# A change to a kernel

A Trainium2 kernel in raw Bass. Each change is traced through the code before it is run; then its result is given, and at the end why.

## The inputs

From the reference program:

~~~python
kernel_name = 'mk_adaln_ffn_d4_seqx_r8_b45e89'
~~~

The reference program's inputs, by name, type and shape:

~~~text
x: float32 [4, 256, 256]
fside_BxSxS_0: float32 [4, 256, 256]
cond_512: float32 [4, 64]
L0_cond_w: float32 [256]
L0_cond_u: float32 [256]
L0_ffn_gate_w: float32 [32, 256]
L0_ffn_gate_bias: float32 [32]
L0_ffn_fc1_w: float32 [128, 256]
L0_ffn_fc2_w: float32 [256, 128]
L0_ffn_w1: float32 [32, 128, 128]
L0_ffn_w2: float32 [32, 128, 128]
L0_ffn_shared_up_w: float32 [512, 256]
L0_ffn_shared_down_w: float32 [256, 512]
L1_cond_w: float32 [256]
L1_cond_u: float32 [256]
L1_ffn_W1: float32 [1024, 256]
L1_ffn_B1: float32 [1024]
L1_ffn_W2: float32 [256, 1024]
L1_ffn_B2: float32 [256]
L2_cond_w: float32 [256]
L2_cond_u: float32 [256]
L2_ffn_gate_weight: float32 [8, 256]
L2_ffn_gate_up_proj: float32 [8, 1024, 256]
L2_ffn_down_proj: float32 [8, 256, 512]
L3_cond_w: float32 [256]
L3_cond_u: float32 [256]
L3_ffn_w1: float32 [1024, 256]
L3_ffn_w2: float32 [1024, 256]
L3_ffn_w3: float32 [256, 1024]
~~~

## The kernel

This version passes the check below. Parts that the changes do not touch are left out, as marked.

~~~python
from contextlib import ExitStack
import concourse.bass as bass
from concourse import mybir
F32 = mybir.dt.float32
F32R = mybir.dt.float32r
BF16 = mybir.dt.bfloat16
I32 = mybir.dt.int32
ALU = mybir.AluOpType
ACT = mybir.ActivationFunctionType
AX = mybir.AxisListType
P = 128
B, S, C = 4, 256, 256
TOK = B * S
NT = TOK // P
KC = C // P
NBLK = B * KC
# ... lines 17 to 20 left out
EG = E0 // G0
SH = 512
HID = 1024
E2, I2 = 8, 512
TOP2 = 2
NB = (TOP2 * TOK + E2 * (P - 1)) // P
NBW = 24
RING = 3
ROUND = 12582912.0
Q = 127.0
ROUTED_SCALE = 2.5
# ... lines 32 to 38 stand in the diff
    with ExitStack() as ctx:
        sems = {}
        def sem(name):
            if name not in sems:
                sems[name] = ctx.enter_context(nc.semaphore(name))
            return sems[name]
        cursor = [-(-nc.sbuf_base // 32) * 32]
        def sb(name, shape, dt=F32):
            size = 2 if dt == BF16 else 4
            for n in shape[1:]:
                size *= n
            t = nc.alloc_sbuf_tensor_at(name, shape, dt, offset=cursor[0])
            cursor[0] += -(-size // 32) * 32
            return t
        ident = sb("ident", [P, P])
        x = sb("x", [P, NT, C])
        kT = sb("kT", [P, NBLK, S])
        ekk = sb("ekk", [P, NBLK, 2, S])
# ... lines 57 to 63 stand in the diff
        cThi = sb("cThi", [P, KC, TOK], F32R)
        cTlo = sb("cTlo", [P, KC, TOK], F32R)
# ... lines 66 to 68 left out
        euk3 = sb("euk3", [P, NBLK, S])
        assert cursor[0] <= after_turned
        cursor[0] = after_turned
        b1bc = sb("b1bc", [P, HID])
        b2bc = sb("b2bc", [P, C])
# ... lines 74 to 82 left out
        low8 = sb("low8", [P, E2, E2])
        cw0 = sb("cw0", [P, NT, E0])
        cw2 = sb("cw2", [P, NT, E2])
        st = sb("st", [P, 12, NT])
        pt = sb("pt", [P, 8, 2])
        ws = sb("ws", [P, 24])
        mk = sb("mk", [P, NT + 2, E2], BF16)
        below = sb("below", [P, P], BF16)
        every = sb("every", [P, P], BF16)
        lane = sb("lane", [P, P], BF16)
        slab = sb("slab", [P, NBW])
# ... lines 94 to 99 stand in the diff
        sm_raw = sb("sm_raw", [P, KC, E0 + LAT + SH])
        sm_hi = sb("sm_hi", [P, KC, E0 + LAT + SH], F32R)
        sm_lo = sb("sm_lo", [P, KC, E0 + LAT + SH], F32R)
        downw = sb("downw", [P, SH // P, C])
        fc2w = sb("fc2w", [P, C])
# ... lines 105 to 119 left out
        gu = sb("gu", [P, RING, KC, 2 * I2])
        dn = sb("dn", [P, RING, I2 // P, C])
        region2 = cursor[0]
        cursor[0] = region
        gy = sb("gy", [P, B, 2, 2, C])
# ... lines 125 to 130 left out
        slab_of = sb("slab_of", [P, 2 * NT, NBW], BF16)
        slab_val = sb("slab_val", [P, 2 * NT, 2 * NBW], BF16)
        r2c = sb("r2c", [P, 2, NT, E2 * E2])
# ... lines 134 to 137 left out
        qf = sb("qf", [P, 2, C])
        qT = sb("qT", [P, 2, KC, P], BF16)
        xp = sb("xp", [P, 2, HID])
        gl = sb("gl", [P, 3, HID])
        q2T = sb("q2T", [P, 2, HID // P, P], BF16)
        junk = sb("junk", [P, HID])
        cursor[0] = max(cursor[0], slot_end)
        xb = sb("xb", [P, RING, C])
        yb = sb("yb", [P, 2, C])
        rtraw = sb("rtraw", [P, KC, E2])
        lgs = sb("lgs", [P, NT, E2])
        r2 = sb("r2", [P, 10, NT, E2])
        slots = sb("slots", [P, 5, 2, NT])
        nblk = sb("nblk", [P, 6, E2])
        owner = sb("owner", [P, NBW, E2])
        owner_f = sb("owner_f", [P, 2, NBW])
        owner_i = sb("owner_i", [P, NBW], I32)
        row_f = sb("row_f", [P, 4, NBW])
        row_i = sb("row_i", [P, NBW], I32)
        dest_i = sb("dest_i", [P, NBW], I32)
# ... lines 158 to 161 left out
        q1raw = sb("q1raw", [P, KC, HID])
        q2raw = sb("q2raw", [P, HID // P, C])
        q1w = sb("q1w", [P, KC, HID], BF16)
        q2w = sb("q2w", [P, HID // P, C], BF16)
        cursor[0] = region3
        traw = sb("traw", [P, KC * HID])
        tw = sb("tw", [P, 3, KC * HID], BF16)
        assert max(cursor[0], region3 + 24 * 1024) <= nc.sbuf_usable_end
        bank = [ctx.enter_context(nc.psum_tensor(f"bank{i}", [P, 512], F32)) for i in range(8)]
        def one(ap, spec, **kw):
            return ap.rearrange(spec, **kw)
        DONE = [NBLK, 3 * NBLK, 3 * NBLK, 4 * NBLK]
# ... lines 174 to 178 left out
            return bank[(2, 3, 5, 6)[n % 4]]
        def cond2_bank(b):
# ... lines 181 to 186 stand in the diff
            return bank[(4, 7)[half]][:, 0:2 * P]
        def down_bank(v):
# ... lines 189 to 191 left out
        def _(sp):
            for b in range(B):
                sp.dma_start(kT[:, 2 * b:2 * b + 2, :], kt_d[:, 2 * b:2 * b + 2, :]).then_inc(sem(f"kT_in{b}"), 16)
                if b == 0:
                    for dst, src in ((te, te_d), (wl, w_d), (ul, u_d)):
                        sp.dma_start(dst[:], src).then_inc(sem("small_in"), 16)
                if b < 2:
                    sp.dma_start(x[:, TH * b:TH * b + TH, :], x_d[:, TH * b:TH * b + TH, :]).then_inc(sem(f"x_in{b}"), 16)
            sp.dma_start(sm_raw[:], sm_d).then_inc(sem("sm_in"), 16)
            sp.dma_start(gbias[:], gbias_d).then_inc(sem("l0_in"), 16)
            sp.dma_start(downw[:], down_d).then_inc(sem("l0_in"), 16)
            sp.dma_start(fc2w[:], fc2_d).then_inc(sem("l0_in"), 16)
            for dst, src in ((q1raw, q1_d), (q2raw, q2_d)):
                sp.dma_start(dst[:], src).then_inc(sem("q_in"), 16)
            for dst, src in ((b1bc, q1b_d), (b2bc, q2b_d)):
                sp.dma_start(dst[:], src).then_inc(sem("qb_in"), 16)
            def expert_weights(i, o):
                eg = 2 * i + o
                wait(sp, sem("w1_split"), eg - 1)
                sp.dma_start(w1raw[:, o, :], w1_d[:, eg, :]).then_inc(sem(f"w1_in{o}"), 16)
                wait(sp, sem("y_done"), 8 * eg - 8)
# ... lines 213 to 219 stand in the diff
            sp.dma_start(rtraw[:], rt_d).then_inc(sem("rt_in"), 16)
            for b in range(B):
                sp.wait_ge(sem("cond_ready"), 8 + b + 1)
                sp.dma_start(cond_d.rearrange("(t p) c -> p t c", p=P)[:, 2 * b:2 * b + 2, :],
                             cond[:, 2 * b:2 * b + 2, :]).then_inc(sem("cond_out"), 16)
            def ternary_in(m):
                if m == 0:
                    sp.wait_ge(sem("x2_ready"), NT)
                wait(sp, sem("t_quant"), m)
                sp.dma_start(traw[:], (t1_d, t2_d, t3_d)[m]).then_inc(sem("t_in"), 16)
            def block_weights(b):
                e = sp.value_load(owner_i[0:1, b:b + 1], min_val=0, max_val=E2 - 1)
                wait(sp, sem("up_done"), b - RING + 1)
                sp.dma_start(gu[:, b % RING, :, :], gu_d[bass.ds(e, 1), :, :, :].rearrange("o p k n -> p (o k) n")
                             ).then_inc(sem(f"gu_in{b % RING}"), 16)
                wait(sp, sem("d_done"), b - RING + 1)
                sp.dma_start(dn[:, b % RING, :, :], dn_d[bass.ds(e, 1), :, :, :].rearrange("o p k n -> p (o k) n")
# ... lines 237 to 242 stand in the diff
            sp.wait_ge(sem("y_out0"), 16 * ((NB + 1) // 2))
            sp.wait_ge(sem("y_out1"), 16 * (NB // 2))
            for b in range(B):
                for k in range(2):
                    rows_k = y_d[k * TOK + 2 * P * b:k * TOK + 2 * P * b + 2 * P, :]
                    sp.dma_start(gy[:, b, k, :, :], rows_k.rearrange("(t p) c -> p t c", p=P)).then_inc(sem(f"gy_in{b}"), 16)
            for t in range(NT):
                sp.wait_ge(sem("x4_ready"), t + 1)
                sp.dma_start(out_d[:, t, :], x[:, t, :]).then_inc(sem("out_done"), 16)
            sp.wait_ge(sem("out_done"), 16 * NT)
        @block.gpsimd
# ... lines 254 to 261 stand in the diff
            pool.memset(bw[:], 0.0).then_inc(sem("bw_zero"), 1)
# ... lines 263 to 268 stand in the diff
                               pattern=[[-1, P]], channel_multiplier=1).then_inc(sem("ident_ready"), 1)
            for low, n in ((low4, G0), (low8, E2)):
                pool.affine_select(out=low[:], in_=low[:], compare_op=ALU.is_gt, fill=0.0, base=0,
# ... lines 272 to 278 stand in the diff
                pool.iota(slab[:], [[1, NBW]], base=0, channel_multiplier=0, **kw).then_inc(sem("route_consts"), 1)
                pool.iota(edge[:], [[P, E2]], base=0, channel_multiplier=0, **kw).then_inc(sem("route_consts"), 1)
                pool.iota(tile_no[:], [[1, 2 * NT]], base=0, channel_multiplier=0, **kw).then_inc(sem("route_consts"), 1)
                pool.iota(spare[:], [[P, NBW]], base=2 * TOK + 1, channel_multiplier=1, **kw).then_inc(sem("route_consts"), 1)
                pool.iota(lane1[:], [[0, 1]], base=1, channel_multiplier=1, **kw).then_inc(sem("route_consts"), 1)
            def wkv_sums(n, blk, p):
                wait_alone("eu_ready", n + 1)
                pool.tensor_tensor(eu[:, p, 0, :], eu[:, p, 1, :], kT[:, blk, :], ALU.mult).then_inc(sem("euv_ready"), 1)
                for d, part in ((1, "den"), (0, "num")):
                    wait_alone("scan_" + part, n + 1)
                    pool.tensor_tensor(fw[:, p, d, :], fw[:, p, d, :], bw[:, p, d, :], ALU.add).then_inc(sem("both_" + part), 1)
# ... lines 290 to 293 left out
            for n in range(NBLK):
                wkv_sums(n, n, n % 2)
            route_consts()
            def split_w1(i, o):
                eg = 2 * i + o
                wait_alone(f"w1_in{o}", 16 * (i + 1))
                wait_alone("z_ready", 8 * eg - 8)
                pool.tensor_scalar(w1hi[:, o, :], w1raw[:, o, :], 1.0, 0.0, ALU.mult, ALU.add).then_inc(sem("w1_high"), 1)
                wait_alone("w1_high", eg + 1)
# ... lines 303 to 306 left out
            def expert_steps(i, last):
                for o in range(4):
                    q = 4 * i + o
# ... lines 310 to 320 stand in the diff
                                           ).then_inc(sem("q_round"), 1)
                    if last and o < 2:
                        pool.wait_ge(sem("q_round"), o + 1)
# ... lines 324 to 330 stand in the diff
                p = t % 2
                pool.wait_ge(sem(known), t // TH + 1)
                wait(pool, sem(free), t - 1)
                pool.tensor_scalar(qf[:, p, :], cond[:, t, :], scale[:, t:t + 1], ROUND, ALU.mult, ALU.add
# ... lines 335 to 338 left out
            for t in range(NT):
                if t + 3 < NT:
# ... lines 341 to 350 stand in the diff
            def gather_block(b):
                wait(pool, sem("xbt_ready"), b - RING + 1)
                pool.indirect_dma_start(xb[:, b % RING, :], None, cond_d,
                                        bass.IndirectOffsetOnAxis(ap=row_i[:, b:b + 1], axis=0)
                                        ).then_inc(sem(f"xb_in{b % RING}"), 16)
            def scatter_block(b):
                pool.wait_ge(sem("y_ready"), b + 1)
                pool.indirect_dma_start(y_d, bass.IndirectOffsetOnAxis(ap=dest_i[:, b:b + 1], axis=0), yb[:, b % 2, :], None
                                        ).then_inc(sem(f"y_out{b % 2}"), 16)
            def late_value(i):
                n = 3 * NBLK + i
# ... lines 362 to 364 left out
            def late_sum(i, d, part):
                n, p = 3 * NBLK + i, i % 2
                pool.wait_ge(sem("scan_" + part), n + 1)
                pool.tensor_tensor(fw[:, p, d, :], fw[:, p, d, :], bw[:, p, d, :], ALU.add).then_inc(sem("both_" + part), 1)
# ... lines 369 to 375 left out
            pool.wait_ge(sem("routed"), ROUTED["rows"])
            pool.wait_ge(sem("cond_out"), 16 * B)
            for b in range(RING):
                gather_block(b)
            for b in range(NB):
                if b + RING < NB:
                    gather_block(b + RING)
                if b == 2:
                    pool.wait_ge(sem("routed"), ROUTED["dest"])
                if b >= 2:
                    scatter_block(b - 2)
                if b < 2 * NBLK:
# ... lines 388 to 395 stand in the diff
            scatter_block(NB - 1)
# ... lines 397 to 418 left out
            for t in range(NT):
# ... lines 420 to 427 left out
                pool.tensor_tensor(st[:, 1, t:t + 1], st[:, 0, t:t + 1], ws[:, 23:24], ALU.mult).then_inc(sem("h3_scale"), 1)
        @block.scalar
        def _(act):
# ... lines 431 to 433 left out
            act.activation(wl[:], wl[:], ACT.Exp, scale=-1.0).then_inc(sem("wl_ready"), 1)
            act.wait_ge(sem("wl_ready"), 2)
            act.wait_ge(sem("te_sum"), 1)
            act.activation(tfb[:, 1, :], tfb[:, 0, :], ACT.Exp, scale=-1.0).then_inc(sem("te_exp"), 1)
# ... lines 438 to 442 left out
            def side_exp(b):
                act.wait_ge(sem("kmin_ready"), b + 1)
                act.activation(ekk[:, 2 * b:2 * b + 2, 1, :], ekk[:, 2 * b:2 * b + 2, 1, :], ACT.Exp).then_inc(sem("ek_ready"), 1)
# ... lines 446 to 510 left out
            def relu_scaled(q, i, o, j):
                eg = 2 * i + o // 2
                t = TH * (o % 2) + j
                wait(act, sem("h0_ready"), 4 * q + j - 1)
                wait(act, sem("z_ready"), 4 * q + j + 1)
# ... lines 516 to 522 stand in the diff
                wait(act, sem("t_ready"), 4 * q + e + 1)
                act.activation(hT[:, e % 2, :], bank[6 + e % 2][:], ACT.Copy).then_inc(sem("hT_ready"), 1)
            def latent_copy(s):
                act.wait_ge(sem("y_done"), 8 * EG - 4 + 4 * s)
# ... lines 527 to 532 left out
            def expert_steps(i, last):
                for o in range(4):
# ... lines 535 to 544 left out
                    wkv_exp(NBLK + q, o % 2)
# ... lines 546 to 548 left out
                    hT_copy(q, 3)
                    if more2:
# ... lines 551 to 557 stand in the diff
            def l1_first(t):
                p = t % 2
                act.wait_ge(sem("q1t_ready"), t + 1)
                wait(act, sem("m1_ready"), t - 1)
                act.activation(qT[:, p, :, :], bank[4][:, 0:C], ACT.Copy, bias=-ROUND).then_inc(sem("q1T_ready"), 1)
# ... lines 563 to 567 left out
            def l1_quant(t):
                p = t % 2
                act.wait_ge(sem("q2_scale"), t + 1)
                act.activation(gl[:, p, :], gl[:, p, :], ACT.Copy, bias=ROUND, scale=pt[:, 2, p:p + 1]
# ... lines 572 to 603 left out
            act.wait_ge(sem("kup3_ready"), NBLK)
            act.activation(euk3[:], euk3[:], ACT.Exp).then_inc(sem("euk3_ready"), 1)
            act.wait_ge(sem("routed"), ROUTED["lsub"])
# ... lines 607 to 609 left out
                act.wait_ge(sem("xbt_ready"), b + 1)
# ... lines 611 to 646 left out
            def l3_first(t):
# ... lines 648 to 650 left out
                act.activation(qT[:, p, :, :], bank[4][:, 0:C], ACT.Copy, bias=-ROUND).then_inc(sem("q1T3_ready"), 1)
# ... lines 652 to 659 left out
            def l3_square(t):
# ... lines 661 to 664 left out
                act.activation(junk[:], gl[:, t % 3, :], ACT.Square, scale=HID ** -0.5, accum_out=pt[:, 4, p:p + 1]
# ... lines 666 to 676 left out
        def _(dve):
            count = [0]
            def chain(ins):
                count[0] += 1
                ins.then_inc(sem("dve_step"), 1)
                dve.wait_ge(sem("dve_step"), count[0])
            dve.wait_ge(sem("small_in"), 48)
            dve.tensor_reduce(tfb[:, 0, :], te[:], AX.X, ALU.add).then_inc(sem("te_sum"), 1)
            def side_exp(b):
                dve.wait_ge(sem(f"kT_in{b}"), 16)
                dve.tensor_scalar(ekk[:, 2 * b:2 * b + 2, 1, :], kT[:, 2 * b:2 * b + 2, :], 30.0, None, ALU.min
# ... lines 688 to 696 left out
            dve.tensor_tensor(dec[:], wl[:].rearrange("p l (o k) -> p l o k", o=1).to_broadcast(lbk),
                              per_b[:, 2, :, :, :].to_broadcast(lbk), ALU.mult)
            dve.tensor_copy(ubk[:], ul[:].rearrange("p l (o k) -> p l o k", o=1).to_broadcast(lbk))
            chain(dve.tensor_copy(gain[:], per_b[:, 3, 0, :, :].to_broadcast([P, B, KC])))
            side_exp(1)
            decf = dec[:].rearrange("p l b k -> p (l b k)")
# ... lines 703 to 717 stand in the diff
                    wait(dve, sem("G_ready"), n - 1)
                if part % 2 == 0:
# ... lines 720 to 729 stand in the diff
                dve.tensor_scalar(fw[:, p, 1, :], fw[:, p, 1, :], 1e-8, None, ALU.max).then_inc(sem("den_ready"), 1)
            def gain_reciprocal(n, p):
                wait(dve, sem("den_ready"), n + 1)
                dve.reciprocal(fw[:, p, 1, :], fw[:, p, 1, :]).then_inc(sem("rden_ready"), 1)
            def gain_out(n, l, blk, p):
                wait(dve, sem("sum_num"), n + 1)
                wait(dve, sem("rden_ready"), n + 1)
                dve.scalar_tensor_tensor(out=GT[:, l % 2, blk, :], in0=fw[:, p, 0, :], scalar=col(gf, blk),
                                         in1=fw[:, p, 1, :], op0=ALU.mult, op1=ALU.mult).then_inc(sem("G_ready"), 1)
            def wkv_gain(n, l, blk, p):
                gain_max(n, p)
                gain_reciprocal(n, p)
                gain_out(n, l, blk, p)
# ... lines 743 to 856 left out
            dve.tensor_tensor(cw0[:], r(10).rearrange("p (t e) -> p t e", e=E0),
                              rt[:, 11, 2 * NT:3 * NT].rearrange("p (t o) -> p t o", o=1).to_broadcast([P, NT, E0]),
# ... lines 859 to 861 left out
            def weight_max(m):
                if m == 0:
                    dve.wait_ge(sem("q_in"), 32)
                dve.tensor_reduce(ws[:, m:m + 1], (q1raw, q2raw)[m][:].rearrange("p k n -> p (k n)"), AX.X, ALU.max,
                                  apply_absolute_value=True).then_inc(sem("wmax_part"), 1)
            def weight_scale():
                dve.wait_ge(sem("wmax_ready"), 1)
                chain(dve.reciprocal(ws[:, 4:6], ws[:, 2:4]))
                dve.tensor_scalar(ws[:, 6:8], ws[:, 4:6], Q, None, ALU.mult).then_inc(sem("wscale_ready"), 1)
                dve.wait_ge(sem("wscale_ready"), 1)
                chain(dve.tensor_scalar(ws[:, 4:6], ws[:, 2:4], 1.0 / (Q * Q), None, ALU.mult))
# ... lines 873 to 887 left out
            def expert_steps(i, last):
                for o in range(4):
                    q = 4 * i + o
                    n, l, blk, p = NBLK + q, 1 + o % 2, 2 * i + o // 2, o % 2
                    wkv_kup(n, l, blk, p)
                    for j in range(4):
# ... lines 894 to 897 left out
                        wkv_scan(n, l, blk, p, j)
# ... lines 899 to 910 stand in the diff
                t = slice(TH * s, TH * s + TH)
                dve.wait_ge(sem("cond_ready"), 6 + 2 * s)
                chain(dve.tensor_reduce(st[:, 0, t], cond[:, t, :], AX.X, ALU.max, apply_absolute_value=True))
                chain(dve.reciprocal(st[:, 1, t], st[:, 0, t]))
                dve.tensor_scalar(st[:, 2, t], st[:, 1, t], Q, None, ALU.mult).then_inc(sem("row_scale"), 1)
                chain(dve.tensor_scalar(st[:, 3, t], st[:, 0, t], ws[:, 4:5], None, ALU.mult))
# ... lines 917 to 925 left out
            def l1_scales(t):
# ... lines 927 to 929 left out
                chain(dve.tensor_reduce(pt[:, 0, p:p + 1], gl[:, p, :], AX.X, ALU.max, apply_absolute_value=True))
                chain(dve.reciprocal(pt[:, 1, p:p + 1], pt[:, 0, p:p + 1]))
                dve.tensor_scalar(pt[:, 3, p:p + 1], pt[:, 0, p:p + 1], ws[:, 5:6], None, ALU.mult)
                dve.tensor_scalar(pt[:, 2, p:p + 1], pt[:, 1, p:p + 1], Q, None, ALU.mult).then_inc(sem("q2_scale"), 1)
            def l1_out(t):
                dve.wait_ge(sem("m2_ready"), t + 1)
                dve.wait_ge(sem("xb_ready"), t + 1)
                dve.scalar_tensor_tensor(out=x[:, t, :], in0=bank[7][:, 0:C], scalar=pt[:, 3, t % 2:t % 2 + 1],
# ... lines 938 to 942 left out
            for t in range(-3, NT + 1):
# ... lines 944 to 956 left out
                if t == 2:
                    wkv_gain(3 * NBLK - 1, 2, NBLK - 1, 1)
# ... lines 959 to 965 left out
            for i in range(NBLK):
                dve.tensor_scalar(euk3[:, i, :], kT[:, i, :], col(ubf, 3 * NBLK + i), 30.0, ALU.add, ALU.min
                                  ).then_inc(sem("kup3_ready"), 1)
# ... lines 969 to 975 stand in the diff
            ranks(lgs[:], low8, E2, sq[0], sq[1], r2[:, 5, :, :])
            dve.tensor_scalar(mk[:, 1:NT + 1, :], r2[:, 5, :, :], float(TOP2), None, ALU.is_lt).then_inc(sem("routed"), 1)
            chain(dve.tensor_reduce(r2[:, 0, :, 0:1], lgs[:], AX.X, ALU.max))
            dve.tensor_tensor(r2[:, 1, :, :], lgs[:], per_token(0), ALU.subtract).then_inc(sem("routed"), 1)
            place = bank[6][:, 0:NT * E2].rearrange("p (t e) -> p t e", e=E2)
            total = bank[6][:, NT * E2:(NT + 1) * E2]
            dve.wait_ge(sem("routed"), ROUTED["mk"])
            dve.wait_ge(sem("summed"), SUMMED["place"])
            steps = r2c[:, 0, 0, :].rearrange("p (e j) -> p e j", j=E2)
            chain(dve.tensor_tensor(steps, total.rearrange("p (e o) -> p e o", o=1).to_broadcast([P, E2, E2]),
# ... lines 986 to 991 stand in the diff
            chain(dve.tensor_tensor(r2[:, 7, :, :], r2[:, 6, :, :], mk[:, 1:NT + 1, :], ALU.mult))
            dve.tensor_reduce(slots[:, 0, 1, :], r2[:, 7, :, :], AX.X, ALU.max)
            chain(dve.tensor_reduce(slots[:, 1, 0, :], r2[:, 7, :, :], AX.X, ALU.add))
# ... lines 995 to 997 left out
            chain(dve.scalar_tensor_tensor(out=slots[:, 4, :, :], in0=slots[:, 3, :, :], scalar=-float(P), in1=slots[:, 0, :, :],
# ... lines 999 to 1001 left out
            wide = [P, 2 * NT, NBW]
            chain(dve.tensor_tensor(slab_of[:], slab[:].rearrange("p (o j) -> p o j", o=1).to_broadcast(wide),
                                    slab_no.rearrange("p (i o) -> p i o", o=1).to_broadcast(wide), ALU.is_equal))
            dve.tensor_scalar(slab_val[:, :, 0:NBW], slab_of[:], lane1[:, 0:1], None, ALU.mult)
            dve.tensor_tensor(slab_val[:, :, NBW:2 * NBW], slab_of[:],
# ... lines 1007 to 1017 stand in the diff
                                           op0=ALU.mult, op1=ALU.add))
            chain(dve.tensor_scalar(row_f[:, 2, :], row_f[:, 1, :], float(TOK), -float(TOK), ALU.is_ge, ALU.mult))
            dve.scalar_tensor_tensor(out=row_i[:], in0=row_f[:, 1, :], scalar=0.0, in1=row_f[:, 2, :],
                                     op0=ALU.max, op1=ALU.add).then_inc(sem("routed"), 1)
            chain(dve.scalar_tensor_tensor(out=row_f[:, 3, :], in0=row_f[:, 1, :], scalar=0.0, in1=spare[:],
                                           op0=ALU.is_lt, op1=ALU.mult))
            dve.tensor_tensor(dest_i[:], row_f[:, 1, :], row_f[:, 3, :], ALU.add).then_inc(sem("routed"), 1)
            def softmax():
                dve.wait_ge(sem("lexp_ready"), 1)
                chain(dve.tensor_reduce(r2[:, 2, :, 0:1], r2[:, 1, :, :], AX.X, ALU.add))
                chain(dve.reciprocal(r2[:, 3, :, 0:1], r2[:, 2, :, 0:1]))
                chain(dve.tensor_tensor(r2[:, 4, :, :], r2[:, 1, :, :], per_token(3), ALU.mult))
            def top2_weights():
                chain(dve.tensor_tensor(r2[:, 6, :, :], mk[:, 1:NT + 1, :], r2[:, 4, :, :], ALU.mult))
                chain(dve.tensor_reduce(r2[:, 8, :, 0:1], r2[:, 6, :, :], AX.X, ALU.add))
                chain(dve.reciprocal(r2[:, 9, :, 0:1], r2[:, 8, :, 0:1]))
                chain(dve.tensor_tensor(cw2[:], r2[:, 6, :, :], per_token(9), ALU.mult))
                high = slots[:, 0, 1, :].rearrange("p (t o) -> p t o", o=1).to_broadcast([P, NT, E2])
# ... lines 1036 to 1039 left out
                dve.tensor_reduce(cw2p[:, 0, :], r2[:, 2, :, :], AX.X, ALU.add)
                chain(dve.tensor_reduce(cw2p[:, 1, :], r2[:, 3, :, :], AX.X, ALU.add))
            def ternary_sum(m):
                dve.wait_ge(sem("t_in"), 16 * m + 16)
# ... lines 1044 to 1050 stand in the diff
                dve.wait_ge(sem("t_round"), m + 1)
                dve.tensor_scalar(traw[:], traw[:], ROUND + 1.0, ROUND - 1.0, ALU.min, ALU.max).then_inc(sem("t_clipped"), 1)
# ... lines 1053 to 1057 left out
            def late_scan(i, part):
                n, p, d = 3 * NBLK + i, i % 2, 1 - part // 2
                if part == 0:
                    dve.wait_ge(sem("G_ready"), n - 1)
                if part % 2 == 0:
                    dve.tensor_tensor_scan(fw[:, p, d, :], col(decf, n).to_broadcast([P, S]), ekk[:, i, d, :], 0.0, ALU.mult, ALU.add)
                else:
# ... lines 1065 to 1070 stand in the diff
                if b >= 2 and b <= 2 * NBLK and b % 2 == 0:
                    gain_max(3 * NBLK + b // 2 - 1, (b // 2 - 1) % 2)
                block_h(b)
                if b >= 2 and b <= 2 * NBLK and b % 2 == 0:
                    gain_reciprocal(3 * NBLK + b // 2 - 1, (b // 2 - 1) % 2)
                    gain_out(3 * NBLK + b // 2 - 1, 3, b // 2 - 1, (b // 2 - 1) % 2)
                if b == 0:
                    softmax()
                if b == 1:
# ... lines 1080 to 1087 stand in the diff
                for k in range(2):
                    if k:
# ... lines 1090 to 1097 left out
            def rms_max(s):
                t = slice(TH * s, TH * s + TH)
                dve.wait_ge(sem("cond_ready"), 14 + 2 * s)
                dve.tensor_reduce(st[:, 6, t], cond[:, t, :], AX.X, ALU.max, apply_absolute_value=True
                                  ).then_inc(sem("c3_max"), 1)
            def rms_scales(s):
# ... lines 1104 to 1106 left out
                dve.tensor_scalar(st[:, 9, t], st[:, 7, t], ws[:, 21:22], None, ALU.mult)
                dve.tensor_scalar(st[:, 10, t], st[:, 7, t], ws[:, 22:23], None, ALU.mult)
# ... lines 1109 to 1114 left out
            chain(dve.tensor_scalar(ws[:, 21:24], ws[:, 15:18], 1.0 / Q, None, ALU.mult))
# ... lines 1116 to 1158 left out
        def _(pe):
# ... lines 1160 to 1257 left out
            def expert_y(q, i, o, e):
                slot = o // 2
# ... lines 1260 to 1267 stand in the diff
            pe.wait_ge(sem("xl_low"), 2)
            for j in range(4):
# ... lines 1270 to 1297 left out
            def latent_out(s):
                if s == 0:
                    pe.wait_ge(sem("l0_in"), 48)
                    pe.wait_ge(sem("h0_ready"), 4 * 2 * EG)
                pe.wait_ge(sem("ylat_ready"), s + 1)
                for v in range(2 * s, 2 * s + 2):
                    for half in range(2):
                        t = 2 * (v % 2) + half
                        ins = pe.matmul(bank[v if v < 2 else 4 + v][:, half * C:half * C + C],
# ... lines 1307 to 1313 stand in the diff
            turn_gain(1, 2)
            pe.wait_ge(sem("x1_ready"), 3)
# ... lines 1316 to 1344 left out
            def second(t, tag, out_ready, weight):
                wait(pe, sem(out_ready), t)
                for c in range(8):
                    if c % 4 == 0:
                        pe.wait_ge(sem("q2T_ready" + tag), 2 * t + c // 4 + 1)
                    ins = pe.matmul(bank[7][:, 0:C], q2T[:, t % 2, c, :], weight(c), start=(c == 0), stop=(c == 7))
# ... lines 1351 to 1378 left out
            def logits(b):
                pe.wait_ge(sem("cT2_ready"), b + 1)
                for t in (2 * b, 2 * b + 1):
                    for k in range(KC):
                        ins = pe.matmul(bank[5][:, t * E2:t * E2 + E2], cT2[:, k, t * P:t * P + P], rtraw[:, k, :],
# ... lines 1384 to 1391 left out
            logits(1)
            turn_cond2(2)
# ... lines 1394 to 1400 stand in the diff
            for j in range(NT, 0, -1):
                ins = pe.matmul(bank[6][:, (j - 1) * E2:(NT + 1) * E2], every[:], marks[:, 0:(NT + 2 - j) * E2],
                                start=False, stop=(j == 1), skip_group_check=(j > 1))
            ins.then_inc(sem("summed"), 1)
            for i in range(2 * NT):
                pe.wait_ge(sem("lane_ready"), i + 1)
                if i == 0:
# ... lines 1408 to 1413 stand in the diff
                for k in range(KC):
                    ins = pe.transpose(xb_bank(b)[:, k * P:k * P + P], xb[:, b % RING, k * P:k * P + P], ident[:])
                ins.then_inc(sem("xbt_ready"), 1)
            def gate_up(b):
# ... lines 1418 to 1424 stand in the diff
                    ins.then_inc(sem("up_done" if up else "gate_done"), 1)
# ... lines 1426 to 1433 left out
            def block_down(b):
                pe.wait_ge(sem(f"dn_in{b % RING}"), 16 * (b // RING + 1))
                wait(pe, sem("y_ready"), b)
                for j in range(4):
                    if j % 2 == 0:
                        pe.wait_ge(sem("hT2_ready"), 2 * b + j // 2 + 1)
                    ins = pe.matmul(y_bank(b), hT2[:, b % 2, j, :], dn[:, b % RING, j, :], start=(j == 0), stop=(j == 3))
# ... lines 1441 to 1454 left out
            w_first = [lambda k, m=m, h=h: tw[:, m, HID * k + 512 * h:HID * k + 512 * h + 512]
                       for h in range(2) for m in range(2)]
            turn_rows(0, "3", "q13_ready")
            for t in range(-2, NT):
# ... lines 1459 to 1466 left out
                if t >= 0:
                    second(t, "3", "x4_ready", lambda c: tw[:, 2, C * c:C * c + C])
# ... lines 1469 to 1518 left out
~~~

## The check

Each version is built for the chip and then run in the instruction-level simulator with its race detector on. The run must end, and the outputs must be finite and agree with the reference within bounds. A version can fail by a data race, a semaphore race, a deadlock, NaN or inf, wrong values, a read of memory that it has not written, or a refusal by the build. The simulator fills memory that was never written with NaN and refuses most reads of bytes that still belong to an earlier tile.

## Change 1, to the kernel above

~~~diff
--- before.py
+++ after.py
@@ -32,7 +32,7 @@
 ROUTED = {"mk": 1, "lsub": 2, "owner": 3, "rows": 4, "dest": 5}
 SUMMED = {"logit": 1, "place": 2, "rows": 3}
 def wait(eng, sem, value):
-    if not isinstance(value, int) or value > 0:
+    if value > 0:
         eng.wait_ge(sem, value)
 def build(nc, x_d, kt_d, te_d, w_d, u_d, sm_d, gbias_d, down_d, fc2_d, w1_d, w2_d,
           q1_d, q1b_d, q2_d, q2b_d, rt_d, gu_d, dn_d, t1_d, t2_d, t3_d, cond_d, y_d, out_d):
@@ -57,7 +57,6 @@
         GT = sb("GT", [P, 2, NBLK, S])
         eu = sb("eu", [P, 2, 2, S])
         fw = sb("fw", [P, 2, 2, S])
-        ekb = sb("ekb", [P, 2, 2, S])
         bw = sb("bw", [P, 2, 2, S])
         cond = sb("cond", [P, NT, C])
         turned = cursor[0]
@@ -94,6 +93,7 @@
         edge = sb("edge", [P, E2])
         tile_no = sb("tile_no", [P, 2 * NT])
         ones8 = sb("ones8", [P, E2])
+        ones = sb("ones", [P, P])
         lane1 = sb("lane1", [P, 1])
         spare = sb("spare", [P, NBW])
         region = cursor[0]
@@ -181,6 +181,8 @@
             return bank[(4, 0, 1, 2)[b]]
         def xb_bank(b):
             return bank[5][:, 0:C]
+        def total_bank(b):
+            return bank[2 * (b % 2) + 1][:, 0:1]
         def y_bank(b):
             return bank[6][:, 0:C]
         def hidden_bank(half):
@@ -213,7 +215,7 @@
                 sp.dma_start(w2raw[:, o, :, :], w2_d[:, eg, :, :]).then_inc(sem(f"w2_in{o}"), 16)
             expert_weights(0, 0)
             expert_weights(0, 1)
-            with sp.Fori(1, EG // 2) as i:
+            for i in range(1, EG // 2):
                 expert_weights(i, 0)
                 expert_weights(i, 1)
             sp.wait_ge(sem("x1_ready"), 4)
@@ -237,6 +239,8 @@
                              ).then_inc(sem(f"dn_in{b % RING}"), 16)
             sp.wait_ge(sem("routed"), ROUTED["owner"])
             for b in range(NB):
+                if 0 < b < RING:
+                    sp.wait_ge(sem(f"xb_in{b - 1}"), 16)
                 block_weights(b)
                 if b in (1, 8, 14):
                     ternary_in((1, 8, 14).index(b))
@@ -254,8 +258,6 @@
         def _(pool):
             def wait_alone(name, value):
                 wait(pool, sem(name), value)
-                if not isinstance(value, int):
-                    pool.sem_inc(sem("pool_waited"), 1)
             pool.memset(ident[:], 0.0).then_inc(sem("consts"), 1)
             pool.memset(low4[:], 1.0).then_inc(sem("consts"), 1)
             pool.memset(low8[:], 1.0).then_inc(sem("consts"), 1)
@@ -263,6 +265,7 @@
             pool.memset(below[:], 1.0).then_inc(sem("route_consts"), 1)
             pool.memset(every[:], 1.0).then_inc(sem("route_consts"), 1)
             pool.memset(ones8[:], 1.0).then_inc(sem("route_consts"), 1)
+            pool.memset(ones[:], 1.0).then_inc(sem("route_consts"), 1)
             pool.memset(mk[:], 0.0).then_inc(sem("route_consts"), 1)
             pool.wait_ge(sem("consts"), 3)
             pool.affine_select(out=ident[:], in_=ident[:], compare_op=ALU.not_equal, fill=1.0, base=0,
@@ -272,7 +275,7 @@
                                    pattern=[[1, n], [-1, n]], channel_multiplier=0).then_inc(sem("low_ready"), 1)
             def route_consts():
                 kw = dict(allow_small_or_imprecise_dtypes=True)
-                pool.wait_ge(sem("route_consts"), 4)
+                pool.wait_ge(sem("route_consts"), 5)
                 pool.affine_select(out=below[:], in_=below[:], compare_op=ALU.is_gt, fill=0.0, base=0,
                                    pattern=[[1, P]], channel_multiplier=-1).then_inc(sem("route_consts"), 1)
                 pool.iota(lane[:], [[1, P]], base=0, channel_multiplier=0, **kw).then_inc(sem("route_consts"), 1)
@@ -310,11 +313,11 @@
                     if o % 2 and not last:
                         split_w1(i + 1, o // 2)
                     wkv_sums(NBLK + q, 2 * i + o // 2, o % 2)
-                    if isinstance(i, int) and i == 0 and o == 1:
+                    if i == 0 and o == 1:
                         pool.wait_ge(sem("wmax_part"), 2)
                         pool.partition_all_reduce(ws[:, 2:4], ws[:, 0:2], P, bass.bass_isa.ReduceOp.max
                                                   ).then_inc(sem("wmax_ready"), 1)
-                    if isinstance(i, int) and i == 0 and o >= 2:
+                    if i == 0 and o >= 2:
                         raw = (q1raw, q2raw)[o - 2]
                         pool.wait_ge(sem("wscale_ready"), 1)
                         pool.tensor_scalar(raw[:], raw[:], ws[:, 4 + o:5 + o], ROUND, ALU.mult, ALU.add
@@ -324,7 +327,7 @@
                         pool.tensor_scalar((q1w, q2w)[o][:], (q1raw, q2raw)[o][:], -ROUND, 1.0, ALU.add, ALU.mult
                                            ).then_inc(sem("q_quant"), 1)
             expert_steps(0, False)
-            with pool.Fori(1, EG // 2 - 1) as i:
+            for i in range(1, EG // 2 - 1):
                 expert_steps(i, False)
             expert_steps(EG // 2 - 1, True)
             def quant_rows(t, scale, known, ready, free):
@@ -341,10 +344,6 @@
                     quant_rows(t + 3, st[:, 2, :], "row_scale", "q1_ready", "q1t_ready")
                 pool.wait_ge(sem("sig_ready"), 2 + t // TH + 1)
                 pool.tensor_tensor(x[:, t, :], x[:, t, :], b2bc[:], ALU.add).then_inc(sem("xb_ready"), 1)
-            def ternary_total(m):
-                pool.wait_ge(sem("tsum_part"), m + 1)
-                pool.partition_all_reduce(ws[:, 12 + m:13 + m], ws[:, 9 + m:10 + m], P,
-                                          bass.bass_isa.ReduceOp.add).then_inc(sem("tsum_ready"), 1)
             def ternary_write(m):
                 pool.wait_ge(sem("t_clipped"), m + 1)
                 pool.tensor_scalar(tw[:, m, :], traw[:], -ROUND, 1.0, ALU.add, ALU.mult).then_inc(sem("t_quant"), 1)
@@ -388,8 +387,6 @@
                     late_sum(b // 2, 1 - b % 2, ("den", "num")[b % 2])
                     if b % 2 and b // 2 + 1 < NBLK:
                         late_value(b // 2 + 1)
-                if b in (3, 9, 15):
-                    ternary_total((3, 9, 15).index(b))
                 if b in (6, 12, 18):
                     ternary_write((6, 12, 18).index(b))
             scatter_block(NB - 2)
@@ -516,7 +513,7 @@
                 act.wait_ge(sem("cw0_ready"), 1)
                 for e in range(4):
                     ins = act.activation(rl[:, j % 2, e * P:e * P + P], bank[j][:, e * P:e * P + P], ACT.Relu,
-                                         scale=cw0[:, t, bass.ds(4 * eg + e, 1)])
+                                         scale=cw0[:, t, 4 * eg + e:4 * eg + e + 1])
                 ins.then_inc(sem("r_ready"), 1)
             def hT_copy(q, e):
                 wait(act, sem("y_done"), 4 * q + e - 1)
@@ -551,7 +548,7 @@
                         relu_scaled(q + 2, i, o + 2, 0)
                         relu_scaled(q + 2, i, o + 2, 1)
             expert_steps(0, False)
-            with act.Fori(1, EG // 2 - 1) as i:
+            for i in range(1, EG // 2 - 1):
                 expert_steps(i, False)
             expert_steps(EG // 2 - 1, True)
             latent_copy(1)
@@ -703,15 +700,11 @@
             ubf = ubk[:].rearrange("p l b k -> p (l b k)")
             gf = gain[:].rearrange("p b k -> p (b k)")
             def col(ap, i):
-                return ap[:, i:i + 1] if isinstance(i, int) else ap[:, bass.ds(i, 1)]
-            def early(n):
-                return isinstance(n, int) and n < NBLK
+                return ap[:, i:i + 1]
             def wkv_kup(n, l, blk, p):
                 wait(dve, sem("sum_num"), n - 1)
                 dve.tensor_scalar(eu[:, p, 1, :], kT[:, blk, :], col(ubf, NBLK * l + blk), 30.0, ALU.add, ALU.min
                                   ).then_inc(sem("kup_ready"), 1)
-                if not early(n):
-                    dve.tensor_copy(ekb[:, p, :, :], ekk[:, blk, :, :]).then_inc(sem("ekb_ready"), 1)
             def wkv_scan(n, l, blk, p, part):
                 d = 1 - part // 2
                 if part == 0:
@@ -720,10 +713,7 @@
                     dve.tensor_tensor_scan(fw[:, p, d, :], col(decf, NBLK * l + blk).to_broadcast([P, S]),
                                            ekk[:, blk, d, :], 0.0, ALU.mult, ALU.add)
                 else:
-                    if not early(n):
-                        wait(dve, sem("ekb_ready"), n - NBLK + 1)
-                    back = ekk[:, blk, d, S - 1:0:-1] if early(n) else ekb[:, p, d, S - 1:0:-1]
-                    dve.tensor_tensor_scan(bw[:, p, d, S - 2::-1], back, col(decf, NBLK * l + blk).to_broadcast([P, S - 1]),
+                    dve.tensor_tensor_scan(bw[:, p, d, S - 2::-1], ekk[:, blk, d, S - 1:0:-1], col(decf, NBLK * l + blk).to_broadcast([P, S - 1]),
                                            0.0, ALU.add, ALU.mult).then_inc(sem("scan_num" if part == 3 else "scan_den"), 1)
             def gain_max(n, p):
                 wait(dve, sem("sum_den"), n + 1)
@@ -899,12 +889,12 @@
                         if last and o == 3 and j == 2:
                             add_routed(0)
                             add_routed(1)
-                        if j == 2 and not (o == 0 and isinstance(i, int) and i == 0):
+                        if j == 2 and not (o == 0 and i == 0):
                             wkv_gain(n - 1, 1 + (o - 1) % 2, 2 * i + (o - 1) // 2, 1 - p)
-                    if isinstance(i, int) and i == 0:
+                    if i == 0:
                         (lambda: weight_max(0), lambda: weight_max(1), weight_scale, lambda: None)[o]()
             expert_steps(0, False)
-            with dve.Fori(1, EG // 2 - 1) as i:
+            for i in range(1, EG // 2 - 1):
                 expert_steps(i, False)
             expert_steps(EG // 2 - 1, True)
             def row_scales(s):
@@ -969,7 +959,7 @@
             lg = bank[5][:, 0:NT * E2].rearrange("p (t e) -> p t e", e=E2)
             def per_token(i):
                 return r2[:, i, :, 0:1].to_broadcast([P, NT, E2])
-            dve.wait_ge(sem("route_consts"), 11)
+            dve.wait_ge(sem("route_consts"), 12)
             dve.wait_ge(sem("summed"), SUMMED["logit"])
             chain(dve.tensor_copy(lgs[:], lg))
             sq = [r2c[:, i, :, :].rearrange("p t (g h) -> p t g h", g=E2) for i in range(2)]
@@ -986,6 +976,11 @@
                                     edge[:].rearrange("p (o j) -> p o j", o=1).to_broadcast([P, E2, E2]), ALU.is_gt))
             chain(dve.tensor_reduce(nblk[:, 0, :], steps, AX.X, ALU.add))
             chain(dve.tensor_tensor_scan(nblk[:, 1, :], ones8[:], nblk[:, 0, :], 0.0, ALU.mult, ALU.add))
+            wide = [P, NBW, E2]
+            chain(dve.tensor_tensor(owner[:], slab[:].rearrange("p (j o) -> p j o", o=1).to_broadcast(wide),
+                                    nblk[:, 1, :].rearrange("p (o e) -> p o e", o=1).to_broadcast(wide), ALU.is_ge))
+            chain(dve.tensor_reduce(owner_f[:, 0, :], owner[:], AX.X, ALU.add))
+            dve.tensor_scalar(owner_i[:], owner_f[:, 0, :], float(E2 - 1), None, ALU.min).then_inc(sem("routed"), 1)
             chain(dve.tensor_tensor(nblk[:, 2, :], nblk[:, 1, :], nblk[:, 0, :], ALU.subtract))
             chain(dve.scalar_tensor_tensor(out=r2[:, 6, :, :], in0=nblk[:, 2, :].rearrange("p (o e) -> p o e", o=1).to_broadcast([P, NT, E2]),
                                            scalar=float(P), in1=place, op0=ALU.mult, op1=ALU.add))
@@ -1007,11 +1002,6 @@
                               tile_no[:].rearrange("p (i o) -> p i o", o=1).to_broadcast(wide), ALU.mult)
             for i in range(2 * NT):
                 dve.tensor_scalar(lane_of[:, i, :], lane[:], lane_no[:, i:i + 1], None, ALU.is_equal).then_inc(sem("lane_ready"), 1)
-            wide = [P, NBW, E2]
-            chain(dve.tensor_tensor(owner[:], slab[:].rearrange("p (j o) -> p j o", o=1).to_broadcast(wide),
-                                    nblk[:, 1, :].rearrange("p (o e) -> p o e", o=1).to_broadcast(wide), ALU.is_ge))
-            chain(dve.tensor_reduce(owner_f[:, 0, :], owner[:], AX.X, ALU.add))
-            dve.tensor_scalar(owner_i[:], owner_f[:, 0, :], float(E2 - 1), None, ALU.min).then_inc(sem("routed"), 1)
             dve.wait_ge(sem("summed"), SUMMED["rows"])
             chain(dve.tensor_scalar(row_f[:, 0, :], bank[7][:, 0:NBW], -1.0, None, ALU.add))
             chain(dve.scalar_tensor_tensor(out=row_f[:, 1, :], in0=bank[7][:, NBW:2 * NBW], scalar=float(P), in1=row_f[:, 0, :],
@@ -1044,7 +1034,9 @@
                 dve.tensor_reduce(ws[:, 9 + m:10 + m], traw[:], AX.X, ALU.add, apply_absolute_value=True).then_inc(sem("tsum_part"), 1)
             def ternary_round(m):
                 dve.wait_ge(sem("tsum_ready"), m + 1)
-                chain(dve.tensor_scalar(ws[:, 15 + m:16 + m], ws[:, 12 + m:13 + m], 1.0 / (C * HID), 1e-5, ALU.mult, ALU.max))
+                dve.tensor_scalar(ws[:, 15 + m:16 + m], total_bank(4 + 6 * m), 1.0 / (C * HID), 1e-5, ALU.mult, ALU.max
+                                  ).then_inc(sem("tsum_read"), 1)
+                dve.wait_ge(sem("tsum_read"), m + 1)
                 chain(dve.reciprocal(ws[:, 18 + m:19 + m], ws[:, 15 + m:16 + m]))
                 dve.tensor_scalar(traw[:], traw[:], ws[:, 18 + m:19 + m], ROUND, ALU.mult, ALU.add).then_inc(sem("t_round"), 1)
             def ternary_clip(m):
@@ -1065,6 +1057,8 @@
                     dve.tensor_tensor_scan(bw[:, p, d, S - 2::-1], ekk[:, i, d, S - 1:0:-1], col(decf, n).to_broadcast([P, S - 1]),
                                            0.0, ALU.add, ALU.mult).then_inc(sem("scan_num" if part == 3 else "scan_den"), 1)
             for b in range(NB):
+                if b in (4, 10, 16):
+                    ternary_round((4, 10, 16).index(b))
                 if b < 2 * NBLK:
                     late_scan(b // 2, 2 * (b % 2))
                     late_scan(b // 2, 2 * (b % 2) + 1)
@@ -1080,8 +1074,6 @@
                     top2_weights()
                 if b in (2, 8, 14):
                     ternary_sum((2, 8, 14).index(b))
-                if b in (4, 10, 16):
-                    ternary_round((4, 10, 16).index(b))
                 if b in (5, 11, 17):
                     ternary_clip((5, 11, 17).index(b))
             def add_y(t):
@@ -1260,8 +1252,8 @@
                 if o % 2 == 0 and e == 0:
                     pe.wait_ge(sem(f"w2_in{slot}"), 16 * (i + 1))
                 wait(pe, sem("hT_ready"), 4 * q + e + 1)
-                start = isinstance(i, int) and i == 0 and o < 2 and e == 0
-                stop = isinstance(i, int) and i == EG // 2 - 1 and o >= 2 and e == 3
+                start = i == 0 and o < 2 and e == 0
+                stop = i == EG // 2 - 1 and o >= 2 and e == 3
                 pe.matmul(bank[4 + o % 2][:], w2raw[:, slot, e, :], hT[:, e % 2, :], start=start, stop=stop,
                           skip_group_check=True).then_inc(sem("y_done"), 1)
             pe.wait_ge(sem("sh_ready"), 8)
@@ -1307,7 +1299,7 @@
                                         ylat[:, s, t * P:t * P + P], fc2w[:], start=True, stop=True)
                     ins.then_inc(sem("fo_ready"), 1)
             expert_steps(0, False)
-            with pe.Fori(1, EG // 2 - 1) as i:
+            for i in range(1, EG // 2 - 1):
                 expert_steps(i, False)
             expert_steps(EG // 2 - 1, True)
             latent_out(1)
@@ -1394,7 +1386,7 @@
             logits(2)
             turn_cond2(3)
             logits(3).then_inc(sem("summed"), 1)
-            pe.wait_ge(sem("route_consts"), 11)
+            pe.wait_ge(sem("route_consts"), 12)
             pe.wait_ge(sem("routed"), ROUTED["mk"])
             marks = mk[:].rearrange("p t e -> p (t e)")
             pe.matmul(bank[6][:, 0:(NT + 1) * E2], below[:], marks[:, E2:(NT + 2) * E2], start=True, stop=False)
@@ -1408,6 +1400,9 @@
                     pe.wait_ge(sem("x2_ready"), NT)
                 ins = pe.matmul(bank[7][:, 0:2 * NBW], lane_of[:, i, :], slab_val[:, i, :], start=(i == 0), stop=(i == 2 * NT - 1))
             ins.then_inc(sem("summed"), 1)
+            def ternary_total(m):
+                pe.wait_ge(sem("tsum_part"), m + 1)
+                pe.matmul(total_bank(4 + 6 * m), ones[:], ws[:, 9 + m:10 + m], start=True, stop=True).then_inc(sem("tsum_ready"), 1)
             def turn_block(b):
                 pe.wait_ge(sem(f"xb_in{b % RING}"), 16 * (b // RING + 1))
                 wait(pe, sem("xbT_ready"), b)
@@ -1418,7 +1413,11 @@
                 pe.wait_ge(sem("xbT_ready"), b + 1)
                 pe.wait_ge(sem(f"gu_in{b % RING}"), 16 * (b // RING + 1))
                 wait(pe, sem("hm_ready"), b - 1)
+                if b in (4, 10, 16):
+                    ternary_total((4, 10, 16).index(b))
                 for up in range(2):
+                    if up and b in (4, 10, 16):
+                        pe.wait_ge(sem("tsum_read"), (4, 10, 16).index(b) + 1)
                     for k in range(KC):
                         ins = pe.matmul(bank[2 * (b % 2) + up][:], xbT[:, b % 2, k, :], gu[:, b % RING, k, up * I2:up * I2 + I2],
                                         start=(k == 0), stop=(k == KC - 1))
~~~

### Trace

1. The diff, in order.
   - `wait` loses its test for non-int values.
   - `ekb` (2·2·256·4 = 4096 bytes) goes; `ones` (512 bytes) comes, ahead of `region`.
   - `total_bank(b)` names `bank[2 * (b % 2) + 1][:, 0:1]`.
   - `Fori` becomes `range` on sp, pool, act, dve and pe.
   - sp gains waits on `xb_in0` and `xb_in1` in the block loop.
   - `pool_waited` goes.
   - A fifth early memset counts on `route_consts`; waits move 4→5 and 11→12.
   - Pool's `ternary_total` goes.
   - `cw0` and `col` use plain slices; `ekb` copies and waits go.
   - The `owner` computation moves ahead of the slot computation.
   - `ternary_round` reads PSUM, signals `tsum_read`, and moves to the start of its iteration.
   - PE gains `ternary_total` in `gate_up`.

2. Loops. The block index `2 * i + o // 2` must cover NBLK = 8, so `EG // 2` is 4. sp unrolls i = 1, 2, 3 after its explicit 0; the others run 0, then 1 and 2, then 3 with `last`. The old loops had the same bounds. All indices are now ints, so `value > 0` skips only waits of zero or less, which any semaphore meets. In `relu_scaled` the largest printed column is 4·7+3 = 31, the last of 32 experts. For the gain at i = 1, o = 0 the block is 2+(−1) = 1, and n−1 is NBLK+3, the previous step. `start` holds only for i = 0, o < 2, e = 0, and `stop` only for i = 3, o ≥ 2, e = 3, as before. No trip differs.

3. Does the direct backward scan read a changed `ekk`? The new operand is `ekk[:, blk, d, S - 1:0:-1]`, the bytes from which `ekb` was copied. The late scan also reads `ekk[:, i, d, S - 1:0:-1]`, so the values must last beyond this phase. For `bw` reuse, part 0 still has `wait(dve, sem("G_ready"), n - 1)`. That means the gain of n−2 is out, so Pool's add that read the same parity has ended. The `ekb_ready` waits go with their increment.

4. `route_consts` count. Early memsets are `below`, `every`, `ones8`, `ones`, `mk`: 5. Then `below` select, `lane`, `slab`, `edge`, `tile_no`, `spare`, `lane1`: 7. The total is 12. `pool.wait_ge(sem("route_consts"), 5)` can be met only by the five memsets, since later increments follow that wait on Pool. PE's wait for 12 stands before any ternary total, so `ones` is written before PE reads it.

5. Owner moved. Its input `nblk[:, 1, :]` comes from a chained scan, and `slab` is covered by the wait for 12. The `routed` order stays mk 1, lsub 2, owner 3, rows 4, dest 5. `wide` is rebound to `[P, 2 * NT, NBW]` before `slab_of`, so the shape does not leak.
   Does the earlier release let gu/dn DMAs hit bytes still in use? The overlay lines that place slots are left out. `lane_of` and `slab_val` were already read by PE with nothing holding sp back, so an overlap there would not be new. `r2c` has its printed `steps` use finished before the move point. `slab_of` lies beside `slab_val`, and its only printed reader is DVE. An overlap with `slab_of` alone cannot be excluded from unseen offsets, nor is one shown.

6. sp's new waits. At b = 1 sp waits for `xb_in0` ≥ 16. Gather 0 needs `routed` 4 and `cond_out` 16·B; sp issued the cond stores before the loop. Rows come from PE and DVE, with no printed need for block 1 weights. At b = 2, `xb_in1` ≥ 16; gathers 0 to 2 are all issued before Pool's block loop, so no cycle appears.
   Could two gathers mix in `xb_in0`? Gather 3 waits `xbt_ready` ≥ 1, which follows PE's own wait for all 16 of gather 0. The Trainium skill's DMA page warns that two DMAs in flight on one semaphore can fill each other's count; here they are never in flight together.

7. The PE total. For b = 4, 10, 16 `total_bank` is `bank[1][:, 0:1]`. The operands are `ones` as 128×128 stationary and `ws[:, 9 + m:10 + m]` as 128×1 moving, both F32 in SBUF, with a 128×1 output. The logits matmul uses F32 `rtraw` likewise. Every output partition gets the sum over partitions, which is what the all-reduce gave.
   `ws[:, 9 + m]` comes from DVE with `tsum_part`, and `ternary_total` waits m+1. At b = 4 that is DVE iteration 2; at 10, iteration 8; at 16, iteration 14.

8. Is bank 1 free at that point? `wait(pe, sem("hm_ready"), b - 1)` precedes it; at b = 4 the value is 3, so blocks 0 to 2 are through, block 2 being the last user of banks 0 and 1. The up matmul of block 4 stood behind the same wait. After the total, gate matmuls go to bank 0. `pe.wait_ge(sem("tsum_read"), 1)` stands before bank 1 is written again. The PSUM page makes concurrent engine access a collision per bank and quadrant; DVE's read of bank 1 overlaps only bank 0 writes here. The total's start flag clears bits of bank 1 only, and the up group begins with its own `start=(k == 0)`.

9. Does the early `ternary_round` deadlock? DVE at the head of iteration 4 waits for `tsum_ready` 1 from `gate_up(4)`. That needs `hm_ready` 3 (through block 2), `xbT_ready` 5 and gu block 4. Gather 4 is issued in Pool iteration 1, after late sums that need DVE iteration 0. gu 4 needs `up_done` 2 and sp's `ternary_in(0)`, which needs x2. PE's own loop order is left out; it could already ask for nothing produced after `block_h(4)`, which itself needs `gate_up(4)`. What newly falls behind the wait is the iteration's late scans and `gain_max`. They feed Pool sums and a gain that is only output after `block_h(4)`.
   For b = 10, gather 10 is in Pool iteration 7; its predecessor iteration needs scans of DVE iteration 6 and the clip of iteration 5. sp's `ternary_in(1)` at b = 8 needs `t_quant` 1 from Pool iteration 6. For b = 16, `t_quant` 2 needs the clip of iteration 11. Each lies behind DVE's position.
   PE then waits for `tsum_read`, which DVE gives with no further dependency. NB is 3064//128 = 23, so all three trips happen.

10. Visibility inside `ternary_round`. The PSUM read writes `ws[:, 15 + m]`, increments `tsum_read`, and DVE waits for it before the reciprocal. The Vector page says program order alone does not make such a read safe; this wait does. The in-place `traw` write follows the reduction through `tsum_part` and `tsum_ready`. `ws[:, 12 + m]` loses its writer and, in printed lines, its only reader. `ternary_clip` waits `t_round` in iterations 5, 11, 17, still after it.

11. Space falls by a net 3584 bytes in the linear part. Nothing near a limit is created.

12. Weighing. No printed fault was found. The riskiest new access is DVE's read of bank 1 between two PE writes, closed by `pe.wait_ge(sem("tsum_read"), ...)` and `tsum_ready`. Residual risk lies in the overlay of gu/dn with the released owner, and in unseen PE order. The forecast is that the version passes.

Verdict before the run: it passes the check (chance of passing: 86 in 100).

### Result

The version passed the check. It also gave the right result on a Trainium2 chip.

## Why change 1 passed

A near version failed with a data race:

~~~text
PsumBankConflict: PSUM bank conflict (core 0): DVE READ(bank5) and the earlier PE WRITE(bank5) both use PSUM bank 5, partitions 0-31, and nothing orders them: the earlier instruction is PE instruction #990 and engine DVE is only synchronized with PE instructions through #988.
Prior Instruction I-5604 :  PE Matmult out=[dt.float32@bank5_set+128:[[512, 128], [1, 128]]] in=[dt.float32@ident_49_set:[[128, 128], [1, 128]], dt.float32@xb_125_set+640:[[768, 128], [1, 128]]] start_tensor_calc=True stop_tensor_calc=True is_transpose=True tile_size=(128, 128) tile_position=(0, 0)  update:S[xbt_ready]++1
[cut]
~~~

From that version to this one:

~~~diff
--- before.py
+++ after.py
@@ -182,6 +182,6 @@
         def xb_bank(b):
             return bank[5][:, 0:C]
-        def total_bank():
-            return bank[5][:, C:C + 1]
+        def total_bank(b):
+            return bank[2 * (b % 2) + 1][:, 0:1]
         def y_bank(b):
             return bank[6][:, 0:C]
@@ -1035,5 +1035,5 @@
             def ternary_round(m):
                 dve.wait_ge(sem("tsum_ready"), m + 1)
-                dve.tensor_scalar(ws[:, 15 + m:16 + m], total_bank(), 1.0 / (C * HID), 1e-5, ALU.mult, ALU.max
+                dve.tensor_scalar(ws[:, 15 + m:16 + m], total_bank(4 + 6 * m), 1.0 / (C * HID), 1e-5, ALU.mult, ALU.max
                                   ).then_inc(sem("tsum_read"), 1)
                 dve.wait_ge(sem("tsum_read"), m + 1)
@@ -1058,4 +1058,6 @@
                                            0.0, ALU.add, ALU.mult).then_inc(sem("scan_num" if part == 3 else "scan_den"), 1)
             for b in range(NB):
+                if b in (4, 10, 16):
+                    ternary_round((4, 10, 16).index(b))
                 if b < 2 * NBLK:
                     late_scan(b // 2, 2 * (b % 2))
@@ -1073,6 +1075,4 @@
                 if b in (2, 8, 14):
                     ternary_sum((2, 8, 14).index(b))
-                if b in (4, 10, 16):
-                    ternary_round((4, 10, 16).index(b))
                 if b in (5, 11, 17):
                     ternary_clip((5, 11, 17).index(b))
@@ -1403,12 +1403,8 @@
             def ternary_total(m):
                 pe.wait_ge(sem("tsum_part"), m + 1)
-                pe.matmul(total_bank(), ones[:], ws[:, 9 + m:10 + m], start=True, stop=True).then_inc(sem("tsum_ready"), 1)
+                pe.matmul(total_bank(4 + 6 * m), ones[:], ws[:, 9 + m:10 + m], start=True, stop=True).then_inc(sem("tsum_ready"), 1)
             def turn_block(b):
                 pe.wait_ge(sem(f"xb_in{b % RING}"), 16 * (b // RING + 1))
                 wait(pe, sem("xbT_ready"), b)
-                if b in (5, 11, 17):
-                    ternary_total((5, 11, 17).index(b))
-                if b in (6, 12, 18):
-                    pe.wait_ge(sem("tsum_read"), (6, 12, 18).index(b) + 1)
                 for k in range(KC):
                     ins = pe.transpose(xb_bank(b)[:, k * P:k * P + P], xb[:, b % RING, k * P:k * P + P], ident[:])
@@ -1418,5 +1414,9 @@
                 pe.wait_ge(sem(f"gu_in{b % RING}"), 16 * (b // RING + 1))
                 wait(pe, sem("hm_ready"), b - 1)
+                if b in (4, 10, 16):
+                    ternary_total((4, 10, 16).index(b))
                 for up in range(2):
+                    if up and b in (4, 10, 16):
+                        pe.wait_ge(sem("tsum_read"), (4, 10, 16).index(b) + 1)
                     for k in range(KC):
                         ins = pe.matmul(bank[2 * (b % 2) + up][:], xbT[:, b % 2, k, :], gu[:, b % RING, k, up * I2:up * I2 + I2],
~~~

Bank 1 is most exposed while DVE reads the total, since PE is free to run on. In `gate_up(b)` the total goes to `bank[2 * (b % 2) + 1][:, 0:1]`, bank 1 at b = 4, 10, 16. PE then issues only the gate matmuls, to bank 0, before `pe.wait_ge(sem("tsum_read"), ...)` holds back the up matmuls.

The near version put the total in bank 5, column `C`, at the top of `turn_block(5)`, 11 and 17. The same block's transposes then wrote bank 5 at once; its `tsum_read` wait stood only in the next block. The message names that pair: a DVE read of bank 5 and PE #990, a transpose of `xb` at +640 (2·256 + 128: slot 2, second half, as for b = 5, 11, 17), with DVE synchronized only through #988, likely the total. Disjoint columns do not help: the PSUM page's rule is bank × quadrant, and the message says the same.

Moving `ternary_round` ahead of `block_h(b)` matters too: left after it, DVE would likely await the up result while PE awaits `tsum_read` (not run).

The trace in hindsight. Step 8 decided it: `tsum_ready` orders the read after the total, only bank 0 is written meanwhile, and `tsum_read` guards the next write of bank 1.

Step 9 is false in "What newly falls behind the wait is the iteration's late scans and `gain_max`": the old place was after `block_h(b)`, so `block_h`, `gain_reciprocal` and `gain_out` fall behind it as well, and at b = 16 there are no late scans, since `b < 2 * NBLK` fails. Its finding of no cycle still holds.

The overlay doubt in step 5 and PE's loop order in step 9 rested on left-out lines; the pass settles both for the simulator, and the chip run gave the right result. Step 8 also takes from unseen lines what `hm_ready` counts.

To carry over. When a cross-engine result is parked in a PSUM bank that TensorE also uses, list every PE write to that bank between the producing matmul and the wait for the reader's signal, whatever the columns, and check that the reader signals before any step that needs PE's later work.
